# A change to a kernel

A Trainium2 kernel in Tile. Each change is traced through the code before it is run; then its result is given, and at the end why.

## The kernel

This version passes the check below. Parts that the changes do not touch are left out, as marked.

~~~python
import math
from contextlib import ExitStack
import concourse.bass as bass
import concourse.tile as tile
from concourse import mybir
from concourse.bass import ds
from concourse.masks import make_causal_mask, make_identity
from concourse._compat import with_exitstack
# ... lines 9 to 14 stand in the diff
PSUM = bass.MemoryType.PSUM
P = 128
EPS = 1e-5
LAM_INIT = 0.8 - 0.6 * math.exp(-0.3 * 11)
NEG = -1e30
@with_exitstack
def kernel_body(
    ctx: ExitStack,
    tc: tile.TileContext,
    x, Wq1, Wq2, Wk1, Wk2, Wv, Wo, lq1, lk1, lq2, lk2,
    F1, fb1, F2, fb2,
    C1, cb1, C2, cb2, cw,
    gate_w, gate_b, We1, be1, We2, be2, We3, be3,
    ws1, bs1, ws2, bs2, ws3, bs3,
    out,
):
    nc = tc.nc
    B, T, D = x.shape
    NB = T // P
    ND = D // P
    H, HD = lq1.shape
# ... lines 36 to 38 left out
    FF = F1.shape[0]
    NF = FF // P
    TAPS = cw.shape[1]
    PAD = TAPS // 2
    E = gate_w.shape[0]
    NG = 4
    TG = 512
    GB = TG // P
    NGRP = T // TG
    const = ctx.enter_context(tc.tile_pool(name="const", bufs=1))
    small = ctx.enter_context(tc.tile_pool(name="small", bufs=3))
    dram = ctx.enter_context(tc.tile_pool(name="dram", bufs=1, space=bass.MemoryType.DRAM))
# ... lines 51 to 56 stand in the diff
    nc.vector.tensor_copy(ident16, ident)
    causal = const.tile([P, P], F32, name="causal")
    make_causal_mask(nc, causal, mask_val=NEG)
    causal16 = const.tile([P, P], BF16, name="causal16")
    nc.vector.tensor_copy(causal16, causal)
    ones = const.tile([P, P], F32, name="ones")
    nc.vector.memset(ones, 1.0)
    nhalf = const.tile([P, H], F32, name="nhalf")
    nc.vector.memset(nhalf, -0.5)
    def inv_std(var, n, tag):
        ve = small.tile([P, n], F32, tag=f"ve{tag}", name="ve")
        nc.gpsimd.tensor_scalar(ve, var, EPS, 1.0, ALU.add, ALU.mult)
        rstd = small.tile([P, n], F32, tag=f"rstd{tag}", name="rstd")
        nc.gpsimd.tensor_tensor(rstd, ve, nhalf[:, :n], ALU.pow)
        return rstd
    def ln_transposed(xb, n0, dst, c0, work, psum, xn_tag="xn", psum_tag="pt", xn_bufs=None):
        st = small.tile([P, GB, 6], F32, tag="lnst", name="lnst")
        mv = small.tile([P, GB, 2], F32, tag="lnmv", name="lnmv")
        for n in range(GB):
            nc.vector.bn_stats(st[:, n, :], xb[:, n0 + n, :])
        for n in range(GB):
            nc.vector.bn_aggr(mv[:, n, :], st[:, n, :])
        rstd = inv_std(mv[:, :, 1], GB, "ln")
        xn = work.tile([P, GB, D], F32, tag=xn_tag, name="xn", bufs=xn_bufs)
        for n in range(GB):
            nc.vector.tensor_scalar(
                xn[:, n, :], xb[:, n0 + n, :], mv[:, n, 0:1], rstd[:, n : n + 1],
                ALU.subtract, ALU.mult,
            )
        for dc in range(ND):
            pt = psum.tile([P, TG], F32, tag=psum_tag, name="pt")
            for n in range(GB):
                nc.tensor.transpose(
                    pt[:, n * P : (n + 1) * P], xn[:, n, dc * P : (dc + 1) * P], ident
                )
            if dc % 2 == 0:
                nc.scalar.copy(dst[:, dc, c0 : c0 + TG], pt)
            else:
                nc.vector.tensor_copy(dst[:, dc, c0 : c0 + TG], pt)
    def ln_halves(xb, n0, hi, lo, work, psum):
        st = small.tile([P, GB, 6], F32, tag="lnst", name="lnst")
        mv = small.tile([P, GB, 2], F32, tag="lnmv", name="lnmv")
# ... lines 99 to 102 left out
        rstd = inv_std(mv[:, :, 1], GB, "ln")
        xn = work.tile([P, GB, D], F32, tag="xn", name="xn")
# ... lines 105 to 109 left out
        for dc in range(ND):
            pt = psum.tile([P, TG], F32, tag="pt", name="pt")
# ... lines 112 to 117 left out
    def add_normed(y, xs, work, store=None):
        st = small.tile([P, 6], F32, tag="arst", name="arst")
        nc.vector.bn_stats(st, y)
        mv = small.tile([P, 2], F32, tag="armv", name="armv")
        nc.vector.bn_aggr(mv, st)
        rstd = inv_std(mv[:, 1:2], 1, "ar")
        yn = work.tile([P, D], F32, tag="yn", name="yn")
        nc.vector.tensor_scalar(yn, y, mv[:, 0:1], rstd, ALU.subtract, ALU.mult)
        nc.gpsimd.tensor_tensor(xs, xs, yn, ALU.add)
        if store is not None:
            nc.sync.dma_start(store, xs)
    nrow = NF + C1.shape[1] // P + 2 * E + 2 * (ws1.shape[1] // P)
    biasT = const.tile([P, nrow], F32, name="biasT")
    col = {}
    with ExitStack() as L:
        wp = L.enter_context(tc.tile_pool(name="attn_w", bufs=1))
        p1 = L.enter_context(tc.tile_pool(name="attn_1", bufs=1))
        p2 = L.enter_context(tc.tile_pool(name="attn_2", bufs=2))
        p3 = L.enter_context(tc.tile_pool(name="attn_3", bufs=3))
# ... lines 137 to 139 left out
        NQ = H // 2
# ... lines 141 to 145 left out
        scale = 1.0 / math.sqrt(HD)
# ... lines 147 to 161 left out
        for dc in range(ND):
# ... lines 163 to 191 left out
        def bias_columns():
            rows = p2.tile([nrow, P], F32, tag="w2", name="brows")
# ... lines 194 to 205 left out
            pt = pm_tile("pt")
            nc.tensor.transpose(pt[:, :nrow], rows, ident[:nrow, :nrow])
            nc.vector.tensor_copy(biasT, pt[:, :nrow])
        now, waiting, count = [0], [], [0]
        def lazily(fn, columns, first, due):
            count[0] += 1
            waiting.append((now[0] + due, count[0], now[0] + first, columns, fn))
# ... lines 213 to 225 left out
            st = small.tile([P, GB, 6], F32, tag="lnst", name="lnst")
            mv = small.tile([P, GB, 2], F32, tag="lnmv", name="lnmv")
# ... lines 228 to 245 left out
            xnT = p2.tile([P, ND, TG], F32, tag="xnT", bufs=4, name="xnT")
            xnTs[b, g] = xnT
            for dc in range(ND):
                pt = pm_tile("pt")
# ... lines 250 to 308 left out
        def max_rows(b, c):
# ... lines 310 to 315 left out
            pt = pm_tile("pt")
# ... lines 317 to 321 left out
            M = p2.tile([P, T], F32R, tag="M", name="M")
# ... lines 323 to 330 left out
        def attn_out(b, g):
            O, done = Os.pop((b, g)), []
            def head_norm(n):
# ... lines 334 to 336 left out
                rstd = []
# ... lines 338 to 346 left out
                def scale():
# ... lines 348 to 356 left out
            for n in range(GB):
                pt = pm_tile("pt")
# ... lines 359 to 369 left out
        def project(b, i):
# ... lines 371 to 373 left out
            py = pm_tile("ya")
# ... lines 375 to 380 left out
            mv = small.tile([P, 2], F32, tag="armv", name="armv")
            rstd = []
            def stats():
                st = small.tile([P, 6], F32, tag="arst", name="arst")
# ... lines 385 to 388 left out
            def add():
# ... lines 390 to 394 left out
        def ternary(W, dst, tag):
            rows, cols = W.shape[0] // P, W.shape[1] // P
            src = [(r, c) for r in range(rows) for c in range(0, cols, 2)]
            ab = small.tile([P, len(src)], F32, tag=f"tab{tag}", bufs=1, name="tern_ab")
            hs = small.tile([P, 1], F32, tag=f"ths{tag}", bufs=1, name="tern_hs")
# ... lines 400 to 405 left out
            for n in range(len(src)):
                w = load(n)
                lazily(
                    lambda n=n, w=w: nc.vector.tensor_reduce(
                        ab[:, n : n + 1], w, AX.X, ALU.add, apply_absolute_value=True
# ... lines 411 to 413 left out
                yield
            s1 = small.tile([P, 1], F32, tag="tern_s", bufs=1, name="tern_s")
            nc.vector.tensor_reduce(s1, ab, AX.X, ALU.add)
            tot = pm_tile("tern_tot")
            nc.tensor.matmul(tot[:, 0:1], ones, s1, start=True, stop=True)
            sc = small.tile([P, 1], F32, tag=f"tsc{tag}", bufs=1, name="tern_sc")
            nc.vector.tensor_scalar(
                sc, tot[:, 0:1], 1.0 / (W.shape[0] * W.shape[1]), 1e-8, ALU.mult, ALU.max
            )
            nc.vector.tensor_scalar_mul(hs, sc, 0.5)
            nc.vector.tensor_scalar_mul(nhs, sc, -0.5)
            yield
            def signs(n):
                w = load(n)
                lo = p2.tile([P, 2 * P], F32, tag="tlo", bufs=1, name="tern_lo")
                wt = p2.tile([P, 2 * P], F32, tag="tt", bufs=1, name="tern_t")
                def compare():
                    nc.vector.tensor_scalar(lo, w, nhs, None, ALU.is_lt)
                    nc.vector.scalar_tensor_tensor(wt, w, hs, lo, ALU.is_gt, ALU.subtract)
                lazily(compare, 800, 1, 1)
                return wt
            wt = signs(0)
            yield
            for n, (r, c) in enumerate(src):
                pt = pm_tile("pt")
                for k in range(2):
                    nc.tensor.transpose(
                        pt[:, k * P : (k + 1) * P], wt[:, k * P : (k + 1) * P], ident
                    )
                to = p2.tile([P, 2, P], F32, tag="tto", bufs=1, name="tern_o")
                nc.scalar.copy(to.rearrange("p k r -> p (k r)"), pt[:, : 2 * P])
                nc.sync.dma_start(dst[:, c : c + 2, r * P : (r + 1) * P], to)
# ... lines 446 to 451 stand in the diff
            for i, k0 in (
                (3, 0), (4, 0), (2, 0), (0, 0), (1, 0), (5, 0),
                (6, 0), (4, 512), (5, 512), (7, 0), (6, 512), (7, 512),
            )
        ]
        blocks = [(g, kb) for g in range(NGRP) for kb in range(GB * (g + 1))]
        NS_ = len(blocks)
        assert len(units) == NS_ and sorted(units) == [
            (i, k0, min(512, (i + 1) * P - k0))
            for i in range(NB) for k0 in range(0, (i + 1) * P, 512)
        ]
        LEAD = NS_ + 4
        def score_banks():
            return [ps_s.tile([P, 2, 512], F32, tag="sc", name="sc") for _ in range(2)]
        def max_scores(u):
            b, c = order[u // NS_]
            i, k0, w = units[u % NS_]
            Q, KH, KL = quads[b, c][:3]
            if u % NS_ == 0:
                maxima[b, c] = (
                    p2.tile([P, 4, NB], F32, tag="nmx", name="nmx"),
                    p2.tile([P, 4, NB - GB], F32, tag="part", name="part"),
                )
            nmx, part = maxima[b, c]
            diag = k0 + w == (i + 1) * P
            sc = score_banks()
            for K in (KH, KL):
                for r in range(4):
                    rows = slice(32 * r, 32 * r + 32)
                    nc.tensor.matmul(
                        sc[r // 2][:, r % 2, :w], Q[rows, i * P : (i + 1) * P],
                        K[rows, k0 : k0 + w],
# ... lines 484 to 496 left out
        def exponentials(t):
            b, c = order[t // NS_]
            g, kb = blocks[t % NS_]
            Q, KH, KL, M = quads[b, c]
# ... lines 501 to 504 left out
            sc = score_banks()
            for K in (KH, KL):
                for r in range(4):
                    rows = slice(32 * r, 32 * r + 32)
# ... lines 509 to 512 left out
            for r in range(4):
                rows = slice(32 * r, 32 * r + 2)
# ... lines 515 to 518 left out
            for hh in range(2):
                e = p2.tile([P, 2, TG], F32, tag="e", bufs=4, name="e")
                nc.scalar.activation(e[:, :, :w], sc[hh][:, :, :w], AF.Exp)
                if kb >= GB * g:
                    nc.gpsimd.affine_select(
                        out=e[:, :, :P], in_=e[:, :, :P], compare_op=ALU.is_ge,
                        fill=0.0, base=0, pattern=[[0, 2], [1, P]],
                        channel_multiplier=-1,
# ... lines 527 to 530 left out
        def products(t, es):
# ... lines 532 to 534 left out
            last = GB * (g + 1) - 1
            if kb == 0:
                accs[t // NS_, g] = ps_v.tile([P, TG], F32, tag="acc", name="acc")
            acc = accs[t // NS_, g]
# ... lines 539 to 548 left out
        def combine(n, g):
# ... lines 550 to 553 left out
            pt = pm_tile("pt")
# ... lines 555 to 575 left out
            yield
        plan = {}
        def at(n, s, it):
            plan.setdefault(n * NS_ + s, []).append(it)
        def spread(it, places):
            for n, s in places:
                at(n, s, it)
        def later(make, *args):
            def run():
                yield from make(*args)
            return run()
        NQT = len(order)
        for b in range(B):
            n0 = b * NQ
            for g in range(NGRP):
                w = n0 - 6 + g
                spread(later(ln_group, b, g), [(w - 1, 8), (w, 7), (w, 10)])
            wide = [(n0 - 4 + k, s) for k in range(4) for s in ((4, 11) if k % 2 == 0 else (0, 3))]
            for n in range(NB):
                at(*wide[n], later(values, b, n))
            m0 = n0 + NQ
            spread(later(attn_out, b, 0), [(m0 - 1, 9), (m0, 2), (m0, 8), (m0, 10), (m0 + 1, 2)])
            spread(later(attn_out, b, 1), [
                (m0 + 1, 7), (m0 + 2, 2), (m0 + 2, 8), (m0 + 2, 10), (m0 + 3, 2)
            ])
            for n in range(NB):
                at(wide[n][0] + NQ + 4, wide[n][1], later(project, b, n))
        for n, (b, c) in enumerate(order):
            if c % 2 == 0:
                spread(later(queries_keys, b, c // 2), [
                    (n - 3, 4), (n - 3, 6), (n - 3, 8), (n - 3, 11), (n - 2, 0), (n - 2, 3)
                ])
                for g in range(NGRP):
                    at(n - 2, 4 * g, later(spread_rows, b, c, g))
                    at(n - 1, 0, later(spread_rows, b, c + 1, g))
# ... lines 611 to 616 stand in the diff
        total = NQT * NS_
        with tc.manual_schedule():
            bias_columns()
            before = None
            t = min(plan)
            while t <= max(plan) or waiting:
                now[0] = t
                u = t + LEAD
                es = exponentials(t) if 0 <= t < total else None
                for it in plan.get(t, ()):
                    next(it, None)
# ... lines 628 to 636 left out
    xpool = ctx.enter_context(tc.tile_pool(name="x", bufs=1))
    X = []
    for b in range(B):
        xb = xpool.tile([P, NB, D], F32, tag=f"x{b}", name=f"x{b}")
        X.append(xb)
    def load_x(b):
        half = NB // 2
        for h in range(2):
            nc.scalar.dma_start(
                X[b][:, h * half : (h + 1) * half, :],
# ... lines 647 to 649 left out
    lw = ctx.enter_context(tc.tile_pool(name="late_w", bufs=1))
    FB2 = lw.tile([P, D], F32, name="FB2")
    nc.sync.dma_start(FB2, fb2.partition_broadcast(P))
    C1s = lw.tile([P, ND, 2 * D], F32, name="C1s")
    nc.sync.dma_start(C1s, C1.rearrange("(c p) e -> p c e", p=P))
    C2s = lw.tile([P, ND, D], F32, name="C2s")
    nc.sync.dma_start(C2s, C2.rearrange("(c p) e -> p c e", p=P))
    CB2 = lw.tile([P, D], F32, name="CB2")
    nc.sync.dma_start(CB2, cb2.partition_broadcast(P))
    filt = lw.tile([P, ND, TAPS], F32, name="filt")
    rep = D // cw.shape[0]
# ... lines 661 to 669 stand in the diff
    S2 = lw.tile([P, NS, D], F32, name="S2")
    EB2 = lw.tile([E + 1, D], F32, name="EB2")
    GBs = lw.tile([P, E], F32, name="GBs")
# ... lines 673 to 684 stand in the diff
        nc.gpsimd.dma_start(EB2[:E, :], be2)
        nc.gpsimd.dma_start(EB2[E : E + 1, :], bs2.rearrange("(o d) -> o d", o=1))
        nc.gpsimd.dma_start(GBs, gate_b.partition_broadcast(P))
        nc.gpsimd.dma_start(gw, gate_w)
    with ExitStack() as L:
        p1 = L.enter_context(tc.tile_pool(name="ffn_1", bufs=1))
        p2 = L.enter_context(tc.tile_pool(name="ffn_2", bufs=2))
        p3 = L.enter_context(tc.tile_pool(name="ffn_3", bufs=3))
        ps_t = L.enter_context(tc.tile_pool(name="fps_t", bufs=2, space=PSUM))
        ps_h = L.enter_context(tc.tile_pool(name="fps_h", bufs=2, space=PSUM))
        ps_y = L.enter_context(tc.tile_pool(name="fps_y", bufs=2, space=PSUM))
        F1T = p1.tile([P, ND, FF], F32R, name="F1T")
        F2T = p1.tile([P, NF, D], F32R, name="F2T")
        nc.scalar.dma_start(F1T.bitcast(F32), f1d)
        nc.scalar.dma_start(F2T.bitcast(F32), f2d)
        for b in range(1, B):
            load_x(b)
        for b in range(B):
            if b == 1:
                load_experts()
            for g in range(NGRP):
                xh = p2.tile([P, ND, TG], F32R, tag="xh", name="xh")
                xl = p2.tile([P, ND, TG], F32R, tag="xl", name="xl")
                ln_halves(X[b], g * GB, xh, xl, p2, ps_t)
                py = [ps_y.tile([P, 2, D], F32, tag=f"py{j}", name="py") for j in range(2)]
                for f in range(NF):
                    ph = ps_h.tile([P, TG], F32, tag="ph", name="ph")
                    for dc in range(ND):
                        for half in (xh, xl):
                            nc.tensor.matmul(
                                ph, F1T[:, dc, f * P : (f + 1) * P], half[:, dc, :],
# ... lines 716 to 718 left out
                    fb = biasT[:, col["f1"] + f : col["f1"] + f + 1]
                    gl = p2.tile([P, TG], F32, tag="gl", name="gl")
# ... lines 721 to 738 left out
    with ExitStack() as L:
        p1 = L.enter_context(tc.tile_pool(name="conv_1", bufs=1))
        p2 = L.enter_context(tc.tile_pool(name="conv_2", bufs=2))
        ps_t = L.enter_context(tc.tile_pool(name="cps_t", bufs=2, space=PSUM))
        ps_h = L.enter_context(tc.tile_pool(name="cps_h", bufs=4, space=PSUM))
        ps_y = L.enter_context(tc.tile_pool(name="cps_y", bufs=2, space=PSUM))
# ... lines 745 to 758 left out
        for b in range(B):
# ... lines 760 to 762 left out
            for g in range(NGRP):
                xnT = p2.tile([P, ND, TG], F32, tag="xnT", name="xnT")
                ln_transposed(X[b], g * GB, xnT, 0, p2, ps_t)
                for a in range(ND):
                    halves = []
                    for e in (ND + a, a):
                        ph = ps_h.tile([P, TG], F32, tag="ph", name="ph")
                        for dc in range(ND):
                            nc.tensor.matmul(
                                ph, C1s[:, dc, e * P : (e + 1) * P], xnT[:, dc, :],
                                start=(dc == 0), stop=(dc == ND - 1),
                            )
                        halves.append(ph)
                    sg = p2.tile([P, TG], F32, tag="sg", name="sg")
                    nc.scalar.activation(sg, halves[0], AF.Sigmoid, bias=cbias(ND + a), scale=1.0)
                    nc.vector.scalar_tensor_tensor(
                        xc[:, a, PAD + g * TG : PAD + (g + 1) * TG],
                        halves[1], cbias(a), sg, ALU.add, ALU.mult,
                    )
            acc = p2.tile([P, ND, T], F32, tag="acc", name="acc")
            for a in range(ND):
                nc.vector.tensor_scalar_mul(acc[:, a, :], xc[:, a, 0:T], filt[:, a, 0:1])
                for k in range(1, TAPS):
                    nc.vector.scalar_tensor_tensor(
                        acc[:, a, :], xc[:, a, k : k + T], filt[:, a, k : k + 1], acc[:, a, :],
                        ALU.mult, ALU.add,
                    )
            for n in range(NB):
                py = ps_y.tile([P, 512], F32, tag="py", name="py")
                for a in range(ND):
                    nc.tensor.matmul(
                        py[:, :D], acc[:, a, n * P : (n + 1) * P], C2s[:, a, :],
                        start=(a == 0), stop=(a == ND - 1),
                    )
                y = p2.tile([P, D], F32, tag="y", name="y")
                nc.vector.tensor_add(y, py[:, :D], CB2)
                add_normed(y, X[b][:, n, :], p2)
# ... lines 800 to 816 stand in the diff
            nc.vector.memset(tri[:, g, :g], 1.0)
# ... lines 818 to 826 stand in the diff
                    nc.tensor.matmul(
                        pl[:, n * E : (n + 1) * E],
                        xnT[:, dc, n * P : (n + 1) * P], gwT[:, dc, :],
                        start=(dc == 0), stop=(dc == ND - 1),
                    )
            lg = pl[:, : GB * E].rearrange("p (n e) -> p n e", e=E)
            def t(shape, tag):
                return p2.tile(shape, F32, tag=f"g_{tag}", name=f"g_{tag}")
            nm = t([P, GB], "nm")
            nc.vector.tensor_reduce(nm, lg, AX.X, ALU.max, negate=True)
# ... lines 837 to 852 stand in the diff
            m1, m2, m3 = t([P, GB, NG], "m1"), t([P, GB, NG], "m2"), t([P, GB, NG], "m3")
# ... lines 854 to 859 stand in the diff
            sj = gs.unsqueeze(2).to_broadcast([P, GB, NG, NG])
            sg = gs.unsqueeze(3).to_broadcast([P, GB, NG, NG])
            ah, eq = t([P, GB, NG, NG], "ah"), t([P, GB, NG, NG], "eq")
            nc.vector.tensor_tensor(ah, sj, sg, ALU.is_gt)
            nc.vector.tensor_tensor(eq, sj, sg, ALU.is_equal)
# ... lines 865 to 960 stand in the diff
    'L0_ffn_W1', 'L0_ffn_b1', 'L0_ffn_W2', 'L0_ffn_b2',
    'L1_attn_W1', 'L1_attn_b1', 'L1_attn_W2', 'L1_attn_b2', 'L1_attn_conv_shared_weight',
    'L1_ffn_gate_w', 'L1_ffn_gate_b', 'L1_ffn_We1', 'L1_ffn_be1', 'L1_ffn_We2', 'L1_ffn_be2',
    'L1_ffn_We3', 'L1_ffn_be3', 'L1_ffn_ws1', 'L1_ffn_bs1', 'L1_ffn_ws2', 'L1_ffn_bs2',
    'L1_ffn_ws3', 'L1_ffn_bs3',
]
def _build(inputs):
    import numpy as _np
    import concourse.bacc as _bacc
    import concourse.tile as _tile
    from concourse import mybir as _mybir
    nc = _bacc.Bacc("TRN2", target_bir_lowering=False, num_devices=1)
    arrays, args = {}, []
    for name in _INS:
        a = _np.ascontiguousarray(inputs[name])
        arrays[f"in_{name}_dram"] = a
        args.append(
            nc.dram_tensor(
                f"in_{name}_dram", a.shape, _mybir.dt.from_np(a.dtype), kind="ExternalInput"
            ).ap()
        )
    shape = arrays["in_L0_attn_x_dram"].shape
    args.append(
        nc.dram_tensor(
            "out_0_dram", shape, _mybir.dt.from_np(_np.dtype("float32")), kind="ExternalOutput"
# ... lines 986 to 990 left out
def kernel(**inputs):
    from concourse.bass_utils import run_bass_kernel_spmd as _run
# ... lines 993 to 995 left out
~~~

## The check

Each version is built for the chip and then run in the instruction-level simulator with its race detector on. The run must end, and the outputs must be finite and agree with the reference within bounds. A version can fail by a data race, a semaphore race, a deadlock, NaN or inf, wrong values, a read of memory that it has not written, or a refusal by the build. The simulator fills memory that was never written with NaN and refuses most reads of bytes that still belong to an earlier tile. Tile gives a tile its slot at its first write; tiles of one tag take their slots in the order in which the code first writes them, while other ready work may be reordered; a deadlock over slots is found when the kernel is built.

## Change 1, to the kernel above

~~~diff
--- before.py
+++ after.py
@@ -9,6 +9,8 @@
 F32 = mybir.dt.float32
 BF16 = mybir.dt.bfloat16
 F32R = mybir.dt.float32r
+I32 = mybir.dt.int32
+U32 = mybir.dt.uint32
 AF = mybir.ActivationFunctionType
 ALU = mybir.AluOpType
 AX = mybir.AxisListType
@@ -51,6 +53,10 @@
     x1 = dram.tile([B, T, D], F32, name="x1")
     f1d = dram.tile([P, ND, FF], F32, name="f1d")
     f2d = dram.tile([P, NF, D], F32, name="f2d")
+    wall = dram.tile([E, P, 3 * D + 2], F32, name="wall")
+    zd = dram.tile([B * T, D], F32, name="zd")
+    xnd = [dram.tile([2 * T, D], F32, name=f"xnd{g}") for g in range(B // 2)]
+    yd = [dram.tile([4 * T + (E - 1) * P, D], F32, name=f"yd{k}") for k in range(2)]
     ident = const.tile([P, P], F32, name="ident")
     make_identity(nc, ident)
     ident16 = const.tile([P, P], BF16, name="ident16")
@@ -446,6 +452,16 @@
                 if n + 1 < len(src):
                     wt = signs(n + 1)
                 yield
+        def expert_rows(e):
+            for k, W in ((0, We1), (D, We3)):
+                nc.sync.dma_start(
+                    wall[e, :, k : k + D].rearrange("p (c i) -> p c i", c=ND),
+                    W[e].rearrange("(c p) i -> p c i", p=P),
+                )
+            nc.sync.dma_start(wall[e, :, 2 * D : 3 * D], We2[e])
+            for k, c in ((3 * D, "e1"), (3 * D + 1, "e3")):
+                nc.sync.dma_start(wall[e, :, k : k + 1], biasT[:, col[c] + e : col[c] + e + 1])
+            yield
         order = [(b, c) for b in range(B) for c in range(NQ)]
         units = [
             (i, k0, min(512, (i + 1) * P - k0))
@@ -611,6 +627,8 @@
             spread(later(max_rows, b, c), [(n - 1, 8), (n - 1, 9)])
             at(n, 5, later(combine, n, 0))
             at(n + 1, 1, later(combine, n, 1))
+        for e in range(E):
+            at(NQ + 2 * e, 6, later(expert_rows, e))
         free = [(n, s) for n in range(3 * NQ, NQT) for s in (7, 10) if n * NS_ + s not in plan]
         for k, (W, dst) in enumerate(((F1, f1d), (F2, f2d))):
             spread(later(ternary, W, dst, k), free[18 * k : 18 * k + 18])
@@ -661,9 +679,6 @@
     for h in range(cw.shape[0]):
         ac, r0 = divmod(h * rep, P)
         nc.sync.dma_start(filt[r0 : r0 + rep, ac, :], cw[h].partition_broadcast(rep))
-    E1 = lw.tile([P, E, ND, P], F32, name="E1")
-    E3 = lw.tile([P, E, ND, P], F32, name="E3")
-    E2 = lw.tile([P, E, D], F32, name="E2")
     S1 = lw.tile([P, ND, ws1.shape[1]], F32, name="S1")
     S3 = lw.tile([P, ND, ws1.shape[1]], F32, name="S3")
     NS = ws2.shape[0] // P
@@ -673,12 +688,6 @@
     gw = lw.tile([E, D], F32, name="gw")
     gwT = lw.tile([P, ND, E], F32, name="gwT")
     def load_experts():
-        for dc in range(ND):
-            for W, dst in ((We1, E1), (We3, E3)):
-                nc.gpsimd.dma_start(
-                    dst[:, :, dc, :], W[:, dc * P : (dc + 1) * P, :].rearrange("e p i -> p e i")
-                )
-        nc.gpsimd.dma_start(E2, We2.rearrange("e p d -> p e d"))
         nc.gpsimd.dma_start(S1, ws1.rearrange("(c p) e -> p c e", p=P))
         nc.gpsimd.dma_start(S3, ws3.rearrange("(c p) e -> p c e", p=P))
         nc.gpsimd.dma_start(S2, ws2.rearrange("(c p) e -> p c e", p=P))
@@ -800,17 +809,20 @@
     with ExitStack() as L:
         p1 = L.enter_context(tc.tile_pool(name="moe_1", bufs=1))
         p2 = L.enter_context(tc.tile_pool(name="moe_2", bufs=2))
-        p3 = L.enter_context(tc.tile_pool(name="moe_3", bufs=3))
         ps_t = L.enter_context(tc.tile_pool(name="mps_t", bufs=2, space=PSUM))
-        ps_h = L.enter_context(tc.tile_pool(name="mps_h", bufs=4, space=PSUM))
-        ps_y = L.enter_context(tc.tile_pool(name="mps_y", bufs=2, space=PSUM))
+        ps_h = L.enter_context(tc.tile_pool(name="mps_h", bufs=3, space=PSUM))
+        ps_y = L.enter_context(tc.tile_pool(name="mps_y", bufs=3, space=PSUM))
+        NT = 2 * T
+        NGB = NT // P
+        NGT = B * T // NT
+        LT = 2 * NT // P + E - 1
+        EG = E // NG
         pt = ps_t.tile([P, TG], F32, tag="pt", name="pt")
         for dc in range(ND):
             nc.tensor.transpose(
                 pt[:, dc * E : (dc + 1) * E], gw[:, dc * P : (dc + 1) * P], ident[:E, :E]
             )
         nc.vector.tensor_copy(gwT.rearrange("p c e -> p (c e)"), pt[:, : ND * E])
-        EG = E // NG
         tri = p1.tile([P, NG, NG], F32, name="tri")
         nc.vector.memset(tri, 0.0)
         for g in range(1, NG):
@@ -818,9 +830,65 @@
         rev = p1.tile([P, E], F32, name="rev")
         for e in range(E):
             nc.vector.memset(rev[:, e : e + 1], float(E - e))
+        ahead = p1.tile([P, P], F32, name="ahead")
+        nc.gpsimd.affine_select(
+            out=ahead, in_=ones, compare_op=ALU.is_gt, fill=0.0, base=0,
+            pattern=[[1, P]], channel_multiplier=-1,
+        )
+        def ramp(n, step, base, each, name):
+            i = p1.tile([P, n], I32, name=f"{name}_i")
+            nc.gpsimd.iota(i, pattern=[[step, n]], base=base, channel_multiplier=each)
+            f = p1.tile([P, n], F32, name=name)
+            nc.vector.tensor_copy(f, i)
+            return f
+        cols = ramp(P, 1, 0, 0, "cols")
+        rows128 = ramp(NGB, P, 0, 0, "rows128")
+        number = ramp(NGB, P, 0, 1, "number")
         def bc(a, n):
             return a.unsqueeze(2).to_broadcast([P, a.shape[1], n])
-        def gate(xnT):
+        groups = {}
+        def gate(g):
+            G = groups[g] = {
+                "pick": [p2.tile([P, NGB, E], F32, tag=f"pick{r}", name="pick") for r in range(2)],
+                "w": [
+                    p2.tile([P, NGB], F32, tag=f"w{r}", bufs=3, name="w") for r in range(2)
+                ],
+                "M": p2.tile([P, NGB, E], F32, tag="M", name="M"),
+            }
+            for s in range(NGB // GB):
+                yield from gate_part(g, G, s)
+            yield from route(g, G)
+        def gate_part(g, G, s):
+            n0 = g * NGB + s * GB
+            b, nb = divmod(n0, NB)
+            xb = X[b]
+            st = small.tile([P, GB, 6], F32, tag="lnst", name="lnst")
+            mv = small.tile([P, GB, 2], F32, tag="lnmv", name="lnmv")
+            for n in range(GB):
+                nc.vector.bn_stats(st[:, n, :], xb[:, nb + n, :])
+            for n in range(GB):
+                nc.vector.bn_aggr(mv[:, n, :], st[:, n, :])
+            rstd = inv_std(mv[:, :, 1], GB, "ln")
+            yield
+            xn = p2.tile([P, GB, D], F32, tag="xn", name="xn")
+            for n in range(GB):
+                nc.vector.tensor_scalar(
+                    xn[:, n, :], xb[:, nb + n, :], mv[:, n, 0:1], rstd[:, n : n + 1],
+                    ALU.subtract, ALU.mult,
+                )
+            nc.sync.dma_start(
+                xnd[g][s * TG : (s + 1) * TG, :].rearrange("(n p) d -> p n d", p=P), xn
+            )
+            yield
+            xnT = p2.tile([P, ND, TG], F32, tag="xnT", name="xnT")
+            for dc in range(ND):
+                pt = ps_t.tile([P, TG], F32, tag="pt", name="pt")
+                for n in range(GB):
+                    nc.tensor.transpose(
+                        pt[:, n * P : (n + 1) * P], xn[:, n, dc * P : (dc + 1) * P], ident
+                    )
+                nc.scalar.copy(xnT[:, dc, :], pt)
+                yield
             pl = ps_t.tile([P, TG], F32, tag="pt", name="pl")
             for n in range(GB):
                 for dc in range(ND):
@@ -837,16 +905,20 @@
             orig = t([P, GB, E], "orig")
             nc.vector.tensor_tensor(orig, lg, bc(nm, E), ALU.add)
             nc.scalar.activation(orig, orig, AF.Exp)
+            yield
+            hs = [None] * NS
+            hs[0] = shared(xnT, 0)
             sm = t([P, GB], "sm")
             nc.vector.tensor_reduce(sm, orig, AX.X, ALU.add)
             rs = t([P, GB], "rs")
             nc.vector.reciprocal(rs, sm)
             nc.vector.tensor_tensor(orig, orig, bc(rs, E), ALU.mult)
-            s = t([P, GB, E], "s")
+            sc = t([P, GB, E], "s")
             nc.vector.tensor_tensor(
-                s, orig, GBs.unsqueeze(1).to_broadcast([P, GB, E]), ALU.add
-            )
-            ev, od = s[:, :, 0::2], s[:, :, 1::2]
+                sc, orig, GBs.unsqueeze(1).to_broadcast([P, GB, E]), ALU.add
+            )
+            yield
+            ev, od = sc[:, :, 0::2], sc[:, :, 1::2]
             hi, lo = t([P, GB, E // 2], "hi"), t([P, GB, E // 2], "lo")
             nc.vector.tensor_tensor(hi, ev, od, ALU.max)
             nc.vector.tensor_tensor(lo, ev, od, ALU.min)
@@ -854,6 +926,7 @@
             nc.vector.tensor_tensor(m1, hi[:, :, 0::2], hi[:, :, 1::2], ALU.max)
             nc.vector.tensor_tensor(m2, hi[:, :, 0::2], hi[:, :, 1::2], ALU.min)
             nc.vector.tensor_tensor(m3, lo[:, :, 0::2], lo[:, :, 1::2], ALU.max)
+            yield
             nc.vector.tensor_tensor(m2, m2, m3, ALU.max)
             gs = t([P, GB, NG], "gs")
             nc.vector.tensor_tensor(gs, m1, m2, ALU.add)
@@ -865,96 +938,283 @@
             nc.vector.tensor_tensor(
                 eq, eq, tri.unsqueeze(1).to_broadcast([P, GB, NG, NG]), ALU.mult
             )
+            yield
+            hs[1] = shared(xnT, 1)
             nc.vector.tensor_tensor(ah, ah, eq, ALU.add)
             drop = t([P, GB * NG], "drop")
             nc.vector.tensor_reduce(drop, ah.rearrange("p n g j -> p (n g) j"), AX.X, ALU.add)
             nc.vector.tensor_scalar(drop, drop, 1.5, NEG, ALU.is_gt, ALU.mult)
-            s4 = s.rearrange("p n (g k) -> p (n g) k", g=NG)
+            s4 = sc.rearrange("p n (g k) -> p (n g) k", g=NG)
             nc.vector.tensor_tensor(s4, s4, bc(drop, EG), ALU.add)
-            picks = []
+            yield
             for r in range(2):
+                pr = G["pick"][r][:, s * GB : (s + 1) * GB, :]
                 mx = t([P, GB], f"mx{r}")
-                nc.vector.tensor_reduce(mx, s, AX.X, ALU.max)
-                pr = t([P, GB, E], f"pr{r}")
-                nc.vector.tensor_tensor(pr, s, bc(mx, E), ALU.is_equal)
+                nc.vector.tensor_reduce(mx, sc, AX.X, ALU.max)
+                nc.vector.tensor_tensor(pr, sc, bc(mx, E), ALU.is_equal)
                 nc.vector.tensor_tensor(
                     pr, pr, rev.unsqueeze(1).to_broadcast([P, GB, E]), ALU.mult
                 )
                 nc.vector.tensor_reduce(mx, pr, AX.X, ALU.max)
                 nc.vector.tensor_tensor(pr, pr, bc(mx, E), ALU.is_equal)
                 if r == 0:
-                    nc.vector.scalar_tensor_tensor(s, pr, NEG, s, ALU.mult, ALU.add)
-                picks.append(pr)
-            nc.vector.tensor_tensor(picks[0], picks[0], picks[1], ALU.add)
+                    nc.vector.scalar_tensor_tensor(sc, pr, NEG, sc, ALU.mult, ALU.add)
+                yield
+            p0, p1_ = (G["pick"][r][:, s * GB : (s + 1) * GB, :] for r in range(2))
+            both = G["M"][:, s * GB : (s + 1) * GB, :]
+            nc.vector.tensor_tensor(both, p0, p1_, ALU.add)
             cb = t([P, GB, E + 1], "cb")
             nc.vector.memset(cb[:, :, E : E + 1], 1.0)
-            nc.vector.tensor_tensor(cb[:, :, :E], picks[0], orig, ALU.mult)
-            return cb
-        def glu(W1, b1, W3, b3, xnT):
+            nc.vector.tensor_tensor(cb[:, :, :E], both, orig, ALU.mult)
+            wp = t([P, GB, E], "wp")
+            for r, pr in enumerate((p0, p1_)):
+                nc.vector.tensor_tensor(wp, pr, orig, ALU.mult)
+                nc.vector.tensor_reduce(
+                    G["w"][r][:, s * GB : (s + 1) * GB], wp, AX.X, ALU.add
+                )
+            yield
+            yield
+            pc = ps_t.tile([P, TG], F32, tag="pt", name="pc")
+            for n in range(GB):
+                nc.tensor.transpose(pc[: E + 1, n * P : (n + 1) * P], cb[:, n, :], ident)
+            cbT = p2.tile([E + 1, TG], F32, tag="cbT", name="cbT")
+            nc.scalar.copy(cbT, pc[: E + 1, :])
+            yield
+            for n in range(GB):
+                tok = slice(n * P, (n + 1) * P)
+                py = ps_y.tile([P, 512], F32, tag="py", name="py")
+                for j in range(NS):
+                    nc.tensor.matmul(
+                        py[:, :D], hs[j][:, tok], S2[:, j, :], start=(j == 0), stop=False
+                    )
+                nc.tensor.matmul(py[:, :D], cbT[:, tok], EB2, start=False, stop=True)
+                z = p1.tile([P, D], F32, tag="z", bufs=3, name="z")
+                nc.scalar.copy(z, py[:, :D])
+                t0 = (g * NGB + s * GB + n) * P
+                nc.scalar.dma_start(zd[t0 : t0 + P, :], z)
+                if n % 2 == 1:
+                    yield
+        def shared(xnT, j):
             ps = []
-            for W in (W1, W3):
+            for W in (S1, S3):
                 ph = ps_h.tile([P, TG], F32, tag="ph", name="ph")
                 for dc in range(ND):
                     nc.tensor.matmul(
-                        ph, W[dc], xnT[:, dc, :], start=(dc == 0), stop=(dc == ND - 1)
+                        ph, W[:, dc, j * P : (j + 1) * P], xnT[:, dc, :],
+                        start=(dc == 0), stop=(dc == ND - 1),
                     )
                 ps.append(ph)
+            b1, b3 = col["s1"] + j, col["s3"] + j
             sl = p2.tile([P, TG], F32, tag="sl", name="sl")
             nc.scalar.activation(sl, ps[0], AF.Silu, bias=biasT[:, b1 : b1 + 1], scale=1.0)
-            hT = p3.tile([P, TG], F32, tag="hT", name="hT")
+            hT = p2.tile([P, TG], F32, tag=f"hs{j}", name="hs")
             nc.vector.scalar_tensor_tensor(
                 hT, ps[1], biasT[:, b3 : b3 + 1], sl, ALU.add, ALU.mult
             )
             return hT
-        for b in range(B):
-            for g in range(NGRP):
-                xnT = p2.tile([P, ND, TG], F32, tag="xnT", name="xnT")
-                ln_transposed(X[b], g * GB, xnT, 0, p2, ps_t)
-                cb = gate(xnT)
-                pc = ps_t.tile([P, TG], F32, tag="pt", name="pc")
-                for n in range(GB):
-                    nc.tensor.transpose(pc[: E + 1, n * P : (n + 1) * P], cb[:, n, :], ident)
-                cbT = p2.tile([E + 1, TG], F32, tag="cbT", name="cbT")
-                nc.scalar.copy(cbT, pc[: E + 1, :])
-                hs = [
-                    glu(
-                        [S1[:, dc, j * P : (j + 1) * P] for dc in range(ND)], col["s1"] + j,
-                        [S3[:, dc, j * P : (j + 1) * P] for dc in range(ND)], col["s3"] + j,
-                        xnT,
-                    )
-                    for j in range(NS)
-                ]
-                acc = p2.tile([P, GB, D], F32, tag="acc", name="acc")
-                for n in range(GB):
-                    tok = slice(n * P, (n + 1) * P)
-                    py = ps_y.tile([P, 512], F32, tag="py", name="py")
-                    for j in range(NS):
-                        nc.tensor.matmul(
-                            py[:, :D], hs[j][:, tok], S2[:, j, :], start=(j == 0), stop=False
-                        )
-                    nc.tensor.matmul(py[:, :D], cbT[:, tok], EB2, start=False, stop=True)
-                    nc.scalar.copy(acc[:, n, :], py[:, :D])
-                for e in range(E):
-                    hT = glu(
-                        [E1[:, e, dc, :] for dc in range(ND)], col["e1"] + e,
-                        [E3[:, e, dc, :] for dc in range(ND)], col["e3"] + e,
-                        xnT,
-                    )
-                    for n in range(GB):
-                        py = ps_y.tile([P, 512], F32, tag="py", name="py")
-                        nc.tensor.matmul(
-                            py[:, :D], hT[:, n * P : (n + 1) * P], E2[:, e, :],
-                            start=True, stop=True,
-                        )
-                        nc.vector.scalar_tensor_tensor(
-                            acc[:, n, :], py[:, :D], cb[:, n, e : e + 1], acc[:, n, :],
-                            ALU.mult, ALU.add,
-                        )
-                for n in range(GB):
-                    t0 = (g * GB + n) * P
-                    add_normed(
-                        acc[:, n, :], X[b][:, g * GB + n, :], p2, store=out[b, t0 : t0 + P, :]
-                    )
+        def route(g, G):
+            M = G["M"]
+            def t(shape, tag, dt=F32):
+                pool = p1 if dt == F32 else p2
+                return pool.tile(shape, dt, tag=f"r_{tag}", name=f"r_{tag}")
+            pr = ps_h.tile([P, 2, NGB * E], F32, tag="ph", name="pr")
+            mf = M.rearrange("p n e -> p (n e)")
+            nc.tensor.matmul(pr[:, 0, :], ones, mf, start=True, stop=True)
+            nc.tensor.matmul(pr[:, 1, :], ahead, mf, start=True, stop=True)
+            tot, run = t([P, NGB, E], "tot"), t([P, NGB, E], "run")
+            nc.scalar.copy(tot, pr[:, 0, :].rearrange("p (n e) -> p n e", e=E))
+            yield
+            a, d = tot, 1
+            while d < NGB:
+                n = t([P, NGB, E], f"sum{d}")
+                nc.vector.tensor_copy(n[:, :d, :], a[:, :d, :])
+                nc.vector.tensor_tensor(n[:, d:, :], a[:, d:, :], a[:, : NGB - d, :], ALU.add)
+                a, d = n, 2 * d
+            yield
+            cmp = t([P, E, NGB], "cmp")
+            nc.vector.tensor_tensor(
+                cmp, a[:, NGB - 1, :].unsqueeze(2).to_broadcast([P, E, NGB]),
+                rows128.unsqueeze(1).to_broadcast([P, E, NGB]), ALU.is_gt,
+            )
+            nt = t([P, E], "nt")
+            nc.vector.tensor_reduce(nt, cmp, AX.X, ALU.add)
+            e, d = nt, 1
+            while d < E:
+                n = t([P, E], f"tiles{d}")
+                nc.vector.tensor_copy(n[:, :d], e[:, :d])
+                nc.vector.tensor_tensor(n[:, d:], e[:, d:], e[:, : E - d], ALU.add)
+                e, d = n, 2 * d
+            yield
+            tc_ = t([P, LT, E], "tc")
+            nc.vector.tensor_tensor(
+                tc_, cols[:, :LT].unsqueeze(2).to_broadcast([P, LT, E]),
+                e.unsqueeze(1).to_broadcast([P, LT, E]), ALU.is_ge,
+            )
+            te = t([P, LT], "te")
+            nc.vector.tensor_reduce(te, tc_, AX.X, ALU.add)
+            G["expert"] = t([P, LT], "expert", I32)
+            nc.vector.tensor_scalar(G["expert"], te, float(E - 1), None, ALU.min)
+            yield
+            nc.vector.tensor_tensor(nt, e, nt, ALU.subtract)
+            nc.vector.tensor_scalar_mul(nt, nt, float(P))
+            nc.vector.tensor_tensor(run, a, tot, ALU.subtract)
+            nc.vector.tensor_tensor(
+                run, run, nt.unsqueeze(1).to_broadcast([P, NGB, E]), ALU.add
+            )
+            nc.vector.tensor_tensor(
+                run, run, pr[:, 1, :].rearrange("p (n e) -> p n e", e=E), ALU.add
+            )
+            yield
+            pos = t([P, 2, NGB], "pos")
+            for r in range(2):
+                nc.vector.tensor_tensor(tot, G["pick"][r], run, ALU.mult)
+                nc.vector.tensor_reduce(pos[:, r, :], tot, AX.X, ALU.add)
+            G["pos"] = t([P, 2, NGB], "posu", U32)
+            nc.vector.tensor_copy(G["pos"], pos)
+            yield
+            ipos, ilo = t([P, 2 * NGB], "ipos", I32), t([P, 2 * NGB], "ilo", I32)
+            nc.vector.tensor_copy(ipos, pos.rearrange("p r n -> p (r n)"))
+            hi, lo = t([P, 2 * NGB], "rhi"), t([P, 2 * NGB], "rlo")
+            nc.vector.tensor_scalar(ilo, ipos, P - 1, None, ALU.bitwise_and)
+            nc.vector.tensor_copy(lo, ilo)
+            nc.vector.tensor_tensor(hi, pos.rearrange("p r n -> p (r n)"), lo, ALU.subtract)
+            nc.vector.tensor_scalar_mul(hi, hi, 1.0 / P)
+            yield
+            pi = ps_y.tile([P, 512], F32, tag="py", name="pi")
+            k8 = 8
+            for k0 in range(0, 2 * NGB, k8):
+                A = p2.tile([P, k8, P], F32, tag="r_A", name="r_A")
+                nc.vector.tensor_tensor(
+                    A, cols.unsqueeze(1).to_broadcast([P, k8, P]),
+                    bc(lo[:, k0 : k0 + k8], P), ALU.is_equal,
+                )
+                yield
+                C = p2.tile([P, k8, LT], F32, tag="r_C", name="r_C")
+                nc.vector.tensor_tensor(
+                    C, cols[:, :LT].unsqueeze(1).to_broadcast([P, k8, LT]),
+                    bc(hi[:, k0 : k0 + k8], LT), ALU.is_equal,
+                )
+                m0 = k0 % NGB
+                nc.vector.tensor_tensor(C, C, bc(number[:, m0 : m0 + k8], LT), ALU.mult)
+                for k in range(k8):
+                    nc.tensor.matmul(
+                        pi[:, :LT], A[:, k, :], C[:, k, :],
+                        start=(k0 + k == 0), stop=(k0 + k == 2 * NGB - 1),
+                    )
+                yield
+            G["token"] = t([P, LT], "token", U32)
+            nc.vector.tensor_copy(G["token"], pi[:, :LT])
+        tiles = {}
+        def fetch(g, i):
+            G = groups[g]
+            xs = p1.tile([P, D], F32, tag="xs", bufs=6, name="xs")
+            nc.gpsimd.indirect_dma_start(
+                out=xs, out_offset=None, in_=xnd[g],
+                in_offset=bass.IndirectOffsetOnAxis(ap=G["token"][:, i : i + 1], axis=0),
+                bounds_check=NT - 1, oob_is_err=False,
+            )
+            wt = p1.tile([P, wall.shape[2]], F32, tag="wt", bufs=6, name="wt")
+            e = nc.sync.value_load(G["expert"][0:1, i : i + 1], min_val=0, max_val=E - 1)
+            nc.sync.dma_start(wt, wall[ds(e, 1), :, :].rearrange("o p f -> p (o f)"))
+            tiles[g, i] = [xs, wt]
+        def turn(g, i):
+            xs = tiles[g, i][0]
+            pt = ps_t.tile([P, TG], F32, tag="pt", name="pt")
+            for dc in range(ND):
+                nc.tensor.transpose(
+                    pt[:, dc * P : (dc + 1) * P], xs[:, dc * P : (dc + 1) * P], ident
+                )
+            xT = p1.tile([P, D], F32, tag="xT", bufs=3, name="xT")
+            nc.scalar.copy(xT, pt[:, :D])
+            tiles[g, i][0] = xT
+        def inner(g, i):
+            xT, wt = tiles[g, i]
+            ph = ps_h.tile([P, 2, D], F32, tag="ph", name="ph")
+            for m in range(2):
+                for dc in range(ND):
+                    k = (m * ND + dc) * P
+                    nc.tensor.matmul(
+                        ph[:, m, :P], wt[:, k : k + P], xT[:, dc * P : (dc + 1) * P],
+                        start=(dc == 0), stop=(dc == ND - 1),
+                    )
+            sl = p1.tile([P, P], F32, tag="tsl", bufs=3, name="tsl")
+            nc.scalar.activation(sl, ph[:, 0, :P], AF.Silu, bias=wt[:, 3 * D : 3 * D + 1], scale=1.0)
+            hT = p1.tile([P, P], F32, tag="thT", bufs=3, name="thT")
+            nc.vector.scalar_tensor_tensor(
+                hT, ph[:, 1, :P], wt[:, 3 * D + 1 : 3 * D + 2], sl, ALU.add, ALU.mult
+            )
+            tiles[g, i][0] = hT
+        def outer(g, i):
+            hT, wt = tiles.pop((g, i))
+            py = ps_y.tile([P, 512], F32, tag="py", name="py")
+            nc.tensor.matmul(py[:, :D], hT, wt[:, 2 * D : 3 * D], start=True, stop=True)
+            y = p1.tile([P, D], F32, tag="ty", bufs=3, name="ty")
+            nc.scalar.copy(y, py[:, :D])
+            nc.scalar.dma_start(yd[g % 2][i * P : (i + 1) * P, :], y)
+        def collect(g, n, last):
+            G = groups[g]
+            rows = []
+            for r in range(2):
+                y = p1.tile([P, D], F32, tag=f"gy{r}", bufs=3, name="gy")
+                nc.gpsimd.indirect_dma_start(
+                    out=y, out_offset=None, in_=yd[g % 2],
+                    in_offset=bass.IndirectOffsetOnAxis(ap=G["pos"][:, r, n : n + 1], axis=0),
+                    bounds_check=LT * P - 1, oob_is_err=False,
+                )
+                rows.append(y)
+            z = p1.tile([P, D], F32, tag="gz", bufs=3, name="gz")
+            t0 = (g * NGB + n) * P
+            nc.sync.dma_start(z, zd[t0 : t0 + P, :])
+            yield
+            for r in range(2):
+                nc.vector.scalar_tensor_tensor(
+                    z, rows[r], G["w"][r][:, n : n + 1], z, ALU.mult, ALU.add
+                )
+            st = small.tile([P, 6], F32, tag="arst", name="arst")
+            nc.vector.bn_stats(st, z)
+            mv = small.tile([P, 2], F32, tag="armv", name="armv")
+            nc.vector.bn_aggr(mv, st)
+            rstd = inv_std(mv[:, 1:2], 1, "ar")
+            yield
+            nc.vector.tensor_scalar(z, z, mv[:, 0:1], rstd, ALU.subtract, ALU.mult)
+            b, nb = divmod(g * NGB + n, NB)
+            xs = X[b][:, nb, :]
+            (nc.vector if last else nc.gpsimd).tensor_tensor(xs, xs, z, ALU.add)
+            nc.sync.dma_start(out[b, nb * P : (nb + 1) * P, :], xs)
+        def collected(g, last=False):
+            its = [collect(g, n, last) for n in range(NGB)]
+            for k in range(NGB + 2):
+                for n in (k - 2, k - 1, k):
+                    if 0 <= n < NGB:
+                        next(its[n], None)
+                yield
+        def finish(it):
+            for _ in it:
+                pass
+        with tc.manual_schedule():
+            finish(gate(0))
+            FETCH = 4
+            for g in range(NGT):
+                for i in range(FETCH):
+                    fetch(g, i)
+                nxt = gate(g + 1) if g + 1 < NGT else iter(())
+                prev = collected(g - 1) if g > 0 else iter(())
+                for i in range(-2, LT):
+                    if FETCH <= i + FETCH < LT and i >= 0:
+                        fetch(g, i + FETCH)
+                    if i + 2 < LT:
+                        turn(g, i + 2)
+                    if 0 <= i + 1 < LT:
+                        inner(g, i + 1)
+                    if i >= 0:
+                        outer(g, i)
+                    for _ in range(2 if i % 4 else 1):
+                        next(nxt, None)
+                    if i >= 6 and i % 2 == 0:
+                        next(prev, None)
+                finish(nxt)
+                finish(prev)
+            finish(collected(NGT - 1, last=True))
 _INS = [
     'L0_attn_x', 'L0_attn_Wq1', 'L0_attn_Wq2', 'L0_attn_Wk1', 'L0_attn_Wk2', 'L0_attn_Wv',
     'L0_attn_Wo', 'L0_attn_lq1', 'L0_attn_lk1', 'L0_attn_lq2', 'L0_attn_lk2',
~~~

### Trace

1. Hunks in order.
   - Dtypes: adds `I32`, `U32`.
   - DRAM: adds `wall`, `zd`, `xnd`, `yd`.
   - Attention: adds `expert_rows`, five sync DMAs per expert into `wall`, planned at `(NQ + 2 * e, 6)`.
   - Late weights: drops `E1`, `E3`, `E2` and their loads.
   - MoE pools: drops `p3`; `ps_h` goes 4 to 3, `ps_y` 2 to 3.
   - Constants: adds `ahead`, `cols`, `rows128`, `number`.
   - `gate` becomes a generator over 2T tokens, adding `route`.
   - Dense expert loop: replaced by `fetch`, `turn`, `inner`, `outer`, `collect` under `tc.manual_schedule()`.

2. Shapes. `units` reaches i=7, so NB=8, T=1024. `[P, 2, D]` in one bank, together with the two-chunk transposes, fits D=256, ND=2. `hi[:, :, 0::2]` against `[P, GB, NG]` gives E=16. Hence NT=2048, NGB=16, LT = 32+15 = 47, and `yd` has 4096+1920 = 6016 = LT*P rows. B is not printed; NGT = B/2 matches the length of `xnd`.

3. `wall`. Each row holds D columns of We1 (`c i`, 2*128), D of We3 at offset D, D of We2 at 2D, then two bias columns: 770 columns, all written for each of 128 partitions and each e. `biasT` is filled by `bias_columns()`, called before the plan runs. The last item, at NQ+30, is still visited because the loop runs to `max(plan)`. The `free` list only takes s=7 and 10, so s=6 takes none of its places. `fetch` therefore reads complete rows.

4. PSUM. 2+3+3 = 8 banks; `pr` is 2*256*4 = 2048 bytes, `ph` in `inner` is the same. Does the second `start=True` into `pr` or `ph` destroy the first half? The Trainium skill's PSUM page states that such a start clears bits, not data, and the first group is already complete. Closed. `pi` accumulates over 32 matmuls with starts elsewhere in between, but those lie in other tiles, hence other banks.

5. Does holding `pi` or `pr` starve a tag? `pi` is held while `outer` continues; two `py` slots remain in the free pool and each `outer` tile is released by its own copy. `pr` likewise leaves two `ph` slots, and `shared`, which needs two at once, never runs while `pr` is open because `route` follows all four parts. No cycle.

6. Routing arithmetic. `ahead` keeps i-p > 0, so the matmul counts earlier partitions. The scan with d=1,2,4,8 gives inclusive totals across 16 blocks; `run = a - tot` makes them exclusive. `nt` counts ceil(total/128), at most 16 since a token picks an expert once. `e` is the inclusive tile prefix, and `nt` becomes (e-nt)*128. Positions are thus unique and below 6016. `tot` is then scratch, after its last use in `run`.

7. Inverse map. lo = pos & 127, hi = (pos-lo)/128, all exact in fp32. k0 takes 0, 8, 16, 24 and m0 takes 0, 8, 0, 8, so `number` follows the block. `pi[lo, hi]` receives one number of at most 2047; padding positions receive 0. The token is therefore always a valid row of `xnd[g]`, and padding rows compute harmless finite values.

8. Are all rows read by gathers written? `xnd[g]` gets four slices of 512 rows before `finish(gate(0))` or `finish(nxt)` ends. `yd[g % 2]` gets all 47 tiles through `outer`. `zd` gets every block in the gate. `te` is a count of at least 0 and is clipped at 15, so the register stays in range.

9. The sharp question is slots across three groups: `G["w"]` has `bufs=3`, yet `G["pos"]` sits in `p2` with 2. In trip g, `collected(g-1)` reads the old positions while `gate(g+1)` writes new ones. A gate part has 16 yields: 1+1+2+1+1+1+1+1+2+2+1+2. Four parts make 64, and `posu` is written in segment 70. Calls through trip i number 2(i+3) minus the multiples of 4 from 0 to i: at i=36 that is 78-10 = 68, at i=37 it is 70. `collected` starts at i=6, one step every second trip, so the last gather (n=15, k=15) is issued at i=36. The new write at i=37 comes after it and only waits for that gather to finish. The margin is one trip, but there is no cycle.

10. Other two-slot tiles: `expert` and `token` are read only by `fetch(g, ...)` while g+1 is written. `pick` and `M` die within their gate. The gate ends in 80 segments; the main loop offers 86 calls.

11. Pipeline buffers. At trip 0: fetch 4, turn 2, inner 1, outer 0; `wt` has tiles 0 to 4 live, five of six. A middle trip i=20 holds 20 to 24. At i=43 fetching stops with 47 excluded; i=46 runs only `outer`. `xT`, `thT` need two of three. In `collected`, n=k-2 finishes before n=k opens, so three `gy` and `gz` slots suffice.

12. DRAM reuse. Group g+1 writes the buffer read by `collected(g-1)`; `finish(prev)` puts those gathers earlier in program order, and the DRAM tiles give tracked write-after-read dependencies. The Trainium skill's DMA page says queues do not order DMAs, so the order rests on those tracked semaphores, which cover the tiles `yd`, `xnd`, `zd` and `wall`.

13. Operands. The GpSimd instructions `iota`, `affine_select` and the residual add touch SBUF only. Vector instructions take at most one PSUM input: `run` with `pr`, `lg` with `nm`. Casts to I32 and U32 occur in Vector copies, not in HWDGE DMAs. `bitwise_and` runs on I32 input and output. `value_load` takes one I32 element on sync.

14. Space. New MoE tiles add roughly 110 KiB, with `wt` at 6*3080 bytes and `r_A` at 8 KiB, while 48 KiB of expert weights leave. The full total needs B and cannot be formed.

15. Numerics. The combination keeps the old meaning: `w` is the chosen probability, `cbT` times `EB2` adds the expert output biases and the shared bias in `zd`, and the expert rows carry no second bias. The residual normalisation matches `add_normed`.

16. Weighing: no fault follows from the printed lines. The riskiest access is the third `posu` tile, closed by the counts in step 9; next are the indirect reads of `yd`, closed by 47 complete writes and tile tracking. The forecast is a pass, with some doubt left over builder rules and total space.

Verdict before the run: it passes the check (chance of passing: 77 in 100).

### Result

The version passed the check. It also gave the right result on a Trainium2 chip.

## Why change 1 passed

A near version deadlocked:

~~~text
DeadlockException: Deadlock detected!
Tile w_47983 (needed by I-48398, InstTensorReduce from kernel.py::971) is waiting for a slot of tag 'w0' of pool 'moe_2' (bufs=2); all of that tag's slots are held by w_44846, w_45648.
If the tiles on a line above must be live at the same time, raise bufs= for their tag or give some of them another tag.
  line 1253, in kernel: nc, arrays = _build(inputs)
  line 1248, in _build: with _tile.TileContext(nc) as tc:
~~~

From that version to this one (the hunks that bear on the fault; 4 others are left out):

~~~diff
--- before.py
+++ after.py
@@ -852,5 +851,7 @@
             G = groups[g] = {
                 "pick": [p2.tile([P, NGB, E], F32, tag=f"pick{r}", name="pick") for r in range(2)],
-                "w": [p2.tile([P, NGB], F32, tag=f"w{r}", name="w") for r in range(2)],
+                "w": [
+                    p2.tile([P, NGB], F32, tag=f"w{r}", bufs=3, name="w") for r in range(2)
+                ],
                 "M": p2.tile([P, NGB, E], F32, tag="M", name="M"),
             }
@@ -1208,6 +1209,5 @@
                     if i >= 0:
                         outer(g, i)
-                    next(nxt, None)
-                    if i > 40 or i % 4 == 3:
+                    for _ in range(2 if i % 4 else 1):
                         next(nxt, None)
                     if i >= 6 and i % 2 == 0:
~~~

The tightest place is the three-group overlap. In trip g, `gate(g + 1)` writes new weights while `collected(g - 1)` still reads `G["w"][r][:, n : n + 1]` and group g's weights wait their turn, so three `w` tiles per tag are live.

The `tensor_reduce` into `G["w"]` lies in segment 12 of the gate. Two calls per trip, one where i is a multiple of 4, bring it at i=4. The old weights are last read at k=16, i=38.

`bufs=3` on `w` keeps this right. The near version had 2. Its message names a `w` tile needed by an `InstTensorReduce` while two others hold tag `w0`: by the code, groups 0 and 1 against group 2.

With that version's slower calls, and the gate's yields as printed here, segment 12 comes at i=7, still far before i=38. Under `tc.manual_schedule()` the write stood ahead of the reads that free its slot: a cycle. The change of pace in the second hunk alone would not cure it (not run), since it brings the write earlier.

Rule: a tag's live tiles may not exceed `bufs` when the release comes later in the fixed order. The message states the slot part; the order comes from the code. `posu` keeps two slots because its new write comes at i=37, after the last gather at i=36.

The trace in hindsight. Step 9 decided it: it framed the three-group question, noted `bufs=3` on `w`, and its counts for `posu` (68, 70, i=36, i=37) recount correctly. It never counted the `w` write and last read, i=4 and i=38, so step 16's "riskiest" pick misses the tile that the near run shows breaking.

Step 13 is false: "Casts to I32 and U32 occur in Vector copies"; `G["expert"]` is cast by `nc.vector.tensor_scalar`.

Step 14 is false: "add roughly 110 KiB"; the new tags total about 85 KiB with D=256, E=16.

Step 2 infers D and E from shapes; step 3 rests on `bias_columns`, partly left out. The result settles the space and builder doubts. The near message's third `w0` tile also implies at least three groups.

To carry over. When a change interleaves one group's production with an earlier group's consumption under a manual schedule, count for each per-group tile the trip of its new write and the trip of the oldest group's last read, and compare the groups live between them with `bufs`.
